# A change to a kernel

A Trainium2 kernel in Tile for eight cores. Each change is traced through the code before it is run; then its result is given, and at the end why.

## The inputs

From the reference program:

~~~python
kernel_name = 'mk_seq_postln_d1_jaxref_r8_1cb8d7'
~~~

The reference program's inputs, by name, type and shape, before any split over the cores:

~~~text
L0_attn_hidden_states: bfloat16 [4, 256, 256]
L0_attn_ln_w: bfloat16 [256]
L0_attn_ln_b: bfloat16 [256]
L0_attn_W_in: bfloat16 [256, 1288]
L0_attn_dt_bias: bfloat16 [8]
L0_attn_A_log: bfloat16 [8]
L0_attn_D: bfloat16 [8]
L0_attn_norm_w: bfloat16 [512]
L0_attn_W_out: bfloat16 [512, 256]
L0_attn_fc1_w: bfloat16 [256, 1024]
L0_attn_fc1_b: bfloat16 [1024]
L0_attn_fc2_w: bfloat16 [1024, 256]
L0_attn_fc2_b: bfloat16 [256]
L0_ffn_w_fc: bfloat16 [640, 256]
L0_ffn_w_proj: bfloat16 [256, 640]
~~~

## The kernel

This version passes the check below.

~~~python
import contextlib
import concourse.bass as bass
import concourse.tile as tile
from concourse import mybir
AF = mybir.ActivationFunctionType
OP = mybir.AluOpType
BF = mybir.dt.bfloat16
F32 = mybir.dt.float32
PSUM = bass.MemoryType.PSUM
EPS = 1e-5
def input_shard_spec():
    every = ("core_a", "core_b", "hbm")
    return {
        "L0_attn_hidden_states": (("core_a", "core_b"), None, None),
        "L0_ffn_w_fc": (every, None),
        "L0_ffn_w_proj": (every, None),
    }
def kernel(tc, ins, outs):
    nc = tc.nc
    x_in = ins["L0_attn_hidden_states"].ap()
    out = outs[0]
    V, S, G, T, Y = nc.vector, nc.scalar, nc.gpsimd, nc.tensor, nc.sync
    with contextlib.ExitStack() as st:
        sb = st.enter_context(tc.sbuf_pool(name="sb", bufs=1))
        ps = st.enter_context(tc.tile_pool(name="ps", bufs=1, space=PSUM))
        st.enter_context(tc.manual_schedule())
        def sbt(shape, dt, name):
            return sb.tile(shape, dt, name=name)
        def bank(n, name, dt=F32):
            return ps.tile([128, 512 if dt == F32 else 1024], dt, name=name, tag=f"b{n}")
        def mm(o, l, r, start=False, stop=False):
            T.matmul(o, l, r, start=start, stop=stop, skip_group_check=True)
        x2 = sbt([128, 2, 256], BF, "x2")
        W = sbt([128, 2, 776], BF, "W")
        Wz = sbt([128, 2, 512], BF, "Wz")
        F1 = sbt([128, 2, 1024], BF, "F1")
        Wo = sbt([128, 4, 256], BF, "Wo")
        F2 = sbt([128, 8, 256], BF, "F2")
        wfs = sbt([80, 256], BF, "wfs")
        wps = sbt([32, 640], BF, "wps")
        rows = sbt([128, 16], BF, "rows")
        lw = sbt([128, 128], BF, "lw")
        rowb = sbt([128, 8], BF, "rowb")
        lwb = sbt([128, 128], BF, "lwb")
        lwc = sbt([128, 128], BF, "lwc")
        rowd = sbt([128, 256], BF, "rowd")
        w_in = ins["L0_attn_W_in"].ap().rearrange("(c p) n -> p c n", p=128)
        asum = sbt([128, 2], F32, "asum")
        asums = sbt([128, 8, 2], F32, "asums")
        qloc = sbt([128, 320], BF, "qloc")
        qf = sbt([128, 2, 8, 80], BF, "qf")
        qp = sbt([128, 8, 160], BF, "qp")
        every = sbt([128, 8, 256], BF, "every")
        V.memset(lw[:], 0.0)
        V.memset(rows[:], 0.0)
        V.memset(lwb[:], 0.0)
        V.memset(rowb[:], 0.0)
        V.memset(lwc[:], 0.0)
        V.memset(rowd[:], 0.0)
        Y.dma_start(out=x2[:], in_=x_in[0].rearrange("(h p) f -> p h f", p=128))
        S.dma_start(out=lw[0:2, :], in_=ins["L0_attn_ln_w"].ap().rearrange("(k p) -> k p", p=128))
        S.dma_start(out=lw[2:4, :], in_=ins["L0_attn_ln_b"].ap().rearrange("(k p) -> k p", p=128))
        S.preload_act_table_set("natural_log_exp_and_others")
        Y.dma_start(out=wfs[:], in_=ins["L0_ffn_w_fc"].ap())
        Y.dma_start(out=wps[:], in_=ins["L0_ffn_w_proj"].ap())
        Y.dma_start(out=W[:], in_=w_in[:, :, 512:1288])
        Y.dma_start(out=Wz[:], in_=w_in[:, :, 0:512])
        Y.dma_start(out=F1[:], in_=ins["L0_attn_fc1_w"].ap().rearrange("(c p) n -> p c n", p=128))
        Y.dma_start(out=Wo[:], in_=ins["L0_attn_W_out"].ap().rearrange("(c p) n -> p c n", p=128))
        Y.dma_start(out=F2[:], in_=ins["L0_attn_fc2_w"].ap().rearrange("(c p) n -> p c n", p=128))
        onesb = sbt([128, 128], BF, "onesb")
        G.memset(onesb[:], 1.0)
        ident = sbt([128, 128], BF, "ident")
        G.affine_select(ident[:], onesb[:], pattern=[[-1, 128]], compare_op=OP.is_equal, fill=0.0,
                        base=0, channel_multiplier=1)
        G.dma_start(out=rows[0:1, 0:8], in_=ins["L0_attn_A_log"].ap().unsqueeze(0))
        G.dma_start(out=rows[0:1, 8:16], in_=ins["L0_attn_dt_bias"].ap().unsqueeze(0))
        tri = sbt([128, 128], BF, "tri")
        G.affine_select(tri[:], onesb[:], pattern=[[1, 128]], compare_op=OP.is_ge, fill=0.0,
                        base=0, channel_multiplier=-1)
        G.dma_start(out=rowb[0:1, 0:8], in_=ins["L0_attn_D"].ap().unsqueeze(0))
        G.dma_start(out=lwb[0:4, :], in_=ins["L0_attn_norm_w"].ap().rearrange("(c p) -> c p", p=128))
        G.dma_start(out=lwc[0:8, :], in_=ins["L0_attn_fc1_b"].ap().rearrange("(k p) -> k p", p=128))
        G.dma_start(out=rowd[0:1, :], in_=ins["L0_attn_fc2_b"].ap().unsqueeze(0))
        half_g = G.partition_id() % 2
        cc = st.enter_context(tc.collective(replica_groups=[list(range(8))], sems=7,
                                            shared_outs=[asums[:], qf[:], qp[:], every[:]]))
        xown = sbt([128, 256], BF, "xown")
        G.tensor_copy(xown[:], x2[:, bass.ds(half_g, 1), :].rearrange("p a f -> p (a f)"))
        epst = sbt([128, 1], F32, "epst")
        V.memset(epst[:], EPS)
        tab = sbt([128, 2], F32, "tab")
        V.memset(tab[:, 0:1], 0.0)
        V.memset(tab[:, 1:2], 1.0)
        mhalf = sbt([128, 1], F32, "mhalf")
        V.memset(mhalf[:], -0.5)
        onesf = sbt([128, 128], F32, "onesf")
        V.memset(onesf[:], 1.0)
        Sb = sbt([128, 4, 2, 64], BF, "Sb")
        V.memset(Sb[:], 0.0)
        half_v = V.partition_id() % 2
        maskn = sbt([128, 128], BF, "maskn")
        V.tensor_scalar(maskn[:], tri[:], 1.0, 30000.0, op0=OP.subtract, op1=OP.mult)
        sel0 = ident[:, 0:1].to_broadcast([128, 128])
        mask4 = maskn[:].unsqueeze(1).to_broadcast([128, 4, 128])
        sm = bank(0, "sm")
        seg = [bank(1 + g, f"seg{g}") for g in range(2)]
        pt = [bank(4, "ptp", BF), bank(3, "pto", BF)]
        wt = bank(5, "wt", BF)
        wb = bank(7, "wb")
        pd = bank(6, "pd")
        def warm(n, b):
            for _ in range(n):
                mm(b[:], ident[:], onesb[:].unsqueeze(1).to_broadcast([128, 4, 128]), start=True, stop=True)
        warm(5, wb)
        mm(pd[:, 32:40], sel0, rows[:, 0:8], start=True, stop=True)
        for g in range(2):
            mm(seg[g][:], ident[:], mask4, start=True)
        for c in range(2):
            T.transpose(wt[:, c * 80:(c + 1) * 80], wfs[:, c * 128:(c + 1) * 128], ident[0:80, 0:80])
        mm(sm[:, 112:116], lw[:], ident[:, 0:4], start=True, stop=True)
        for c in range(5):
            T.transpose(wt[:, 160 + c * 32:192 + c * 32], wps[:, c * 128:(c + 1) * 128], ident[0:32, 0:32])
        st6 = sbt([128, 2, 6], F32, "st6")
        mv1 = sbt([128, 2, 2], F32, "mv1")
        for t in range(2):
            V.bn_stats(st6[:, t, :], x2[:, t, :])
        for t in range(2):
            V.bn_aggr(mv1[:, t, :], st6[:, t, :])
        rs1 = sbt([128, 2], F32, "rs1")
        Aneg = sbt([128, 8], F32, "Aneg")
        S.activation(rs1[:], mv1[:, :, 1], AF.Ln, bias=epst[:])
        S.activation(rs1[:], rs1[:], AF.Exp, scale=-0.5)
        S.activation(Aneg[:], pd[:, 32:40], AF.Exp)
        S.preload_act_table_set("softplus")
        wT = sbt([128, 320], BF, "wT")
        xn = sbt([128, 2, 256], BF, "xn")
        for t in range(2):
            V.tensor_scalar(xn[:, t, :], x2[:, t, :], mv1[:, t, 0:1], rs1[:, t:t + 1], op0=OP.subtract, op1=OP.mult)
        lnf = sbt([128, 4], F32, "lnf")
        V.tensor_copy(lnf[:], sm[:, 112:116])
        V.tensor_reduce(asum[:], wt[:, 0:320].rearrange("p (w n) -> p w n", w=2), mybir.AxisListType.X, OP.add,
                        apply_absolute_value=True)
        for t in range(2):
            for c in range(2):
                T.transpose(pt[1][:, (t * 2 + c) * 128:(t * 2 + c + 1) * 128], xn[:, t, c * 128:(c + 1) * 128], ident[:])
        for c in range(2):
            T.transpose(pt[0][:, c * 128:(c + 1) * 128], xn[:, 0, c * 128:(c + 1) * 128], ident[:])
        mm(pd[:, 0:16], sel0, rows[:, 8:16].unsqueeze(1).to_broadcast([128, 2, 8]), start=True)
        warm(2, wb)
        hso = sbt([128, 2, 128], BF, "hso")
        hsp = sbt([128, 2, 128], BF, "hsp")
        for c in range(2):
            V.tensor_scalar(hso[:, c, :], pt[1][:, bass.ds(half_v * 256 + c * 128, 128)], lnf[:, c:c + 1], lnf[:, 2 + c:3 + c],
                            op0=OP.mult, op1=OP.add)
            S.activation(hsp[:, c, :], pt[0][:, c * 128:(c + 1) * 128], AF.Identity,
                         bias=lnf[:, 2 + c:3 + c], scale=lnf[:, c:c + 1])
        V.tensor_scalar(Aneg[:], Aneg[:], -1.0, None, op0=OP.mult)
        stri = sbt([128, 128], BF, "stri")
        V.tensor_tensor(stri[:], onesb[:], tri[:], op=OP.subtract)
        halfm = sbt([128, 1], F32, "halfm")
        V.tensor_copy(halfm[:], tab[:, bass.ds(half_v, 1)])
        V.tensor_copy(wT[:], wt[:, 0:320])
        ident2 = sbt([128, 128], BF, "ident2")
        V.tensor_scalar(ident2[:], ident[:], 2.0, None, op0=OP.mult)
        Wc = sbt([128, 2, 4, 2, 64], BF, "Wc")
        for c in range(2):
            G.tensor_copy(Wc[:, c].rearrange("p k g n -> p g k n"),
                          W[:, c, 256:768].rearrange("p (g k n) -> p g k n", g=2, k=4))
        pxb = bank(4, "pxb")
        for t in (0, 1):
            for c in range(2):
                mm(pd[:, t * 8:t * 8 + 8], (hso, hsp)[t][:, c, :], W[:, c, 768:776], stop=(t == 1 and c == 1))
        for c in range(2):
            mm(pxb[:, 256:384], hso[:, c, :], W[:, c, 0:128], start=(c == 0))
        for c in range(2):
            mm(pxb[:, 384:512], W[:, c, 128:256], hso[:, c, :])
        for c in range(2):
            mm(pxb[:, 0:256], hsp[:, c, :], W[:, c, 0:256], stop=(c == 1))
        pc = bank(7, "pc")
        for k in range(4):
            for c in range(2):
                mm(pc[:, k * 128:(k + 1) * 128], Wc[:, c, k].rearrange("p g n -> p (g n)"), hso[:, c, :],
                   start=(k == 0 and c == 0), stop=(k == 3 and c == 1))
        dt = sbt([128, 16], F32, "dt")
        S.activation(dt[:], pd[:, 0:16], AF.Softplus)
        S.preload_act_table_set("exp_and_others")
        dtA = sbt([128, 2, 8], BF, "dtA")
        V.tensor_tensor(dtA[:], dt[:].rearrange("p (t h) -> p t h", t=2),
                        Aneg[:].unsqueeze(1).to_broadcast([128, 2, 8]), op=OP.mult)
        mm(sm[:, 48:56], sel0, rowb[:], start=True)
        mm(sm[:, 56:60], lwb[:], ident[:, 0:4], stop=True)
        dtAn = sbt([128, 8], BF, "dtAn")
        V.tensor_scalar(dtAn[:], dtA[:, 0, :], -1.0, None, op0=OP.mult)
        mm(sm[:, 64:72], tri[:], dtA[:, 0, :], start=True)
        mm(sm[:, 72:80], stri[:], dtA[:, 1, :], stop=True)
        xbs = sbt([128, 512], BF, "xbs")
        V.tensor_copy(xbs[:, 256:512], pxb[:, 256:512])
        V.tensor_copy(xbs[:, 0:256], pxb[:, 0:256])
        ew = sbt([128, 16], F32, "ew")
        S.activation(ew[:], sm[:, 64:80], AF.Exp)
        Db = sbt([128, 12], F32, "Db")
        S.activation(Db[:], sm[:, 48:60], AF.Copy)
        xo = xbs[:, 256:384].rearrange("p (g q) -> p g q", g=2)
        xp = xbs[:, 0:128].rearrange("p (g q) -> p g q", g=2)
        CT = sbt([128, 4, 128], BF, "CT")
        V.tensor_copy(CT[:], pc[:].rearrange("p (k i) -> p k i", k=4))
        for g in range(2):
            for k in range(4):
                h = g * 4 + k
                mm(seg[g][:, k * 128:(k + 1) * 128], dtA[:, 0, h:h + 1].to_broadcast([128, 128]), tri[:])
            mm(seg[g][:], tri[:], dtAn[:, g * 4:g * 4 + 4].unsqueeze(2).to_broadcast([128, 4, 128]), stop=True)
        wp = sbt([128, 8], F32, "wp")
        V.scalar_tensor_tensor(wp[:], dt[:, 8:16], halfm[:], ew[:, 8:16], op0=OP.mult, op1=OP.mult)
        def headmul(eng, dst, src, sc):
            eng.tensor_tensor(dst, src.unsqueeze(2).to_broadcast([128, 2, 4, 64]),
                              sc.rearrange("p (g k) -> p g k", g=2).unsqueeze(3).to_broadcast([128, 2, 4, 64]),
                              op=OP.mult)
        th = sbt([128, 512], BF, "th")
        xdt = sbt([128, 2, 4, 64], BF, "xdt")
        headmul(G, xdt[:], xo, dt[:, 0:8])
        Dx = sbt([128, 2, 4, 64], BF, "Dx")
        headmul(G, Dx[:], xo, Db[:, 0:8])
        inc = cc.remote_dma_broadcast_einops(asums[:], asum[:], remote_sem=cc.sems[0], repeat="R p f -> S p R f")
        cc.wait_inc(cc.sems[0], inc, acquire=[asums[:]])
        xw = sbt([128, 2, 4, 64], BF, "xw")
        headmul(V, xw[:], xp, wp[:])
        pg = [bank(3, "pg0"), bank(4, "pg1")]
        L, M = [], []
        for g in range(2):
            mm(pg[g][:], xbs[g * 64:(g + 1) * 64, 384:512], CT[g * 64:(g + 1) * 64, :, :], start=True, stop=True)
            L.append(sbt([128, 512], BF, f"L{g}"))
            M.append(sbt([128, 512], BF, f"M{g}"))
        pz = bank(5, "pz")
        for c in range(2):
            mm(pz[:], hso[:, c, :], Wz[:, c, :], start=(c == 0), stop=(c == 1))
        pS = bank(7, "pS")
        mm(pS[:], xbs[:, 128:256], xw[:].rearrange("p g k q -> p (g k q)"), start=True, stop=True)
        S.activation(L[0][:], seg[0][:], AF.Exp)
        S.activation(L[1][:], seg[1][:], AF.Exp)
        S.activation(th[:], pz[:], AF.Tanh, scale=0.5)
        V.tensor_tensor(M[0][:], pg[0][:], L[0][:], op=OP.mult)
        for g in range(2):
            S.activation(Sb[g * 64:(g + 1) * 64, :, g, :],
                         pS[g * 64:(g + 1) * 64, g * 256:(g + 1) * 256].rearrange("p (k q) -> p k q", k=4), AF.Copy)
        S.preload_act_table_set("gelu_apprx_tanh_and_others")
        V.tensor_tensor(M[1][:], pg[1][:], L[1][:], op=OP.mult)
        asr = sbt([128, 2], F32, "asr")
        V.tensor_reduce(asr[:], asums[:].rearrange("p r w -> p w r"), mybir.AxisListType.X, OP.add)
        zs = sbt([128, 512], BF, "zs")
        V.scalar_tensor_tensor(zs[:], th[:], 1.0, pz[:], op0=OP.add, op1=OP.mult)
        h1 = sbt([128, 8, 128], BF, "h1")
        ph = [bank(6, "ph0"), bank(3, "ph1")]
        def fc1(b):
            mm(ph[b][:], lwc[:], ident[:, b * 4:4 + b * 4].unsqueeze(2).to_broadcast([128, 4, 128]), start=True)
            for k in range(4):
                n = b * 4 + k
                for c in range(2):
                    mm(ph[b][:, k * 128:(k + 1) * 128], F1[:, c, n * 128:(n + 1) * 128], hso[:, c, :],
                       stop=(k == 3 and c == 1))
            S.activation(h1[:, b * 4:(b + 1) * 4, :], ph[b][:].rearrange("p (k i) -> p k i", k=4), AF.Gelu_apprx_tanh)
        py = [bank(1 + g, f"py{g}") for g in range(2)]
        def intra(g):
            for k in range(4):
                mm(py[g][:, k * 64:(k + 1) * 64], M[g][:, k * 128:(k + 1) * 128], xdt[:, g, k, :], start=(k == 0))
            mm(py[g][:, 0:256], ident[:], Dx[:, g].rearrange("p k q -> p (k q)"))
        fc1(0)
        mm(sm[:, 96:98], onesf[:], asr[:], start=True, stop=True)
        po = bank(7, "po")
        for k in range(4):
            mm(po[:, k * 128:(k + 1) * 128], CT[:, k, :], Sb[:, k].rearrange("p g q -> p (g q)"),
               start=(k == 0), stop=(k == 3))
        intra(0)
        yo = sbt([128, 2, 4, 64], BF, "yo")
        V.tensor_tensor(yo[:], po[:].rearrange("p (k g q) -> p g k q", k=4, g=2),
                        ew[:, 0:8].rearrange("p (g k) -> p g k", g=2).unsqueeze(3).to_broadcast([128, 2, 4, 64]), op=OP.mult)
        intra(1)
        fc1(1)
        for g in range(2):
            mm(py[g][:, 0:256], ident[:], yo[:, g].rearrange("p k q -> p (k q)"), stop=True)
        N = 640 * 256
        thr = sbt([128, 4], F32, "thr")
        V.tensor_scalar(thr[:, 0:2], sm[:, 96:98], 0.7 / N, 0.7e-5, op0=OP.mult, op1=OP.max)
        V.tensor_scalar(thr[:, 2:4], sm[:, 96:98], -0.7 / N, -0.7e-5, op0=OP.mult, op1=OP.min)
        gt = sbt([128, 320], BF, "gt")
        lt = sbt([128, 320], BF, "lt")
        def ternary(w):
            ws = slice(w * 160, (w + 1) * 160)
            V.tensor_scalar(gt[:, ws], wT[:, ws], thr[:, w:w + 1], None, op0=OP.is_gt)
            V.tensor_scalar(lt[:, ws], wT[:, ws], thr[:, 2 + w:3 + w], None, op0=OP.is_lt)
        ternary(0)
        pm = bank(5, "pm")
        mm(pm[:, 0:256], ident2[:], xown[:], start=True)
        mm(pm[:, 0:256], sel0, rowd[:])
        for n in range(4):
            mm(pm[:, 0:256], h1[:, n, :], F2[:, n, :])
        yg = sbt([128, 512], BF, "yg")
        sq = sbt([128, 512], BF, "sq")
        ss = sbt([128, 2], F32, "ss")
        pyt = bank(4, "pyt", BF)
        for g in range(2):
            gs = slice(g * 256, (g + 1) * 256)
            V.tensor_tensor(yg[:, gs], py[g][:, 0:256], zs[:, gs], op=OP.mult)
            S.activation(sq[:, gs], yg[:, gs], AF.Square, accum_out=ss[:, g:g + 1])
            for c in range(g * 2, g * 2 + 2):
                T.transpose(pyt[:, c * 128:(c + 1) * 128], yg[:, c * 128:(c + 1) * 128], ident[:])
        for n in range(4, 8):
            mm(pm[:, 0:256], h1[:, n, :], F2[:, n, :], stop=(n == 7))
        ygT = sbt([128, 512], BF, "ygT")
        V.tensor_copy(ygT[:], pyt[:, 0:512])
        sst = sbt([128, 1], F32, "sst")
        V.tensor_scalar(sst[:], ss[:, 0:1], ss[:, 1:2], 2048 * EPS, op0=OP.add, op1=OP.add)
        V.tensor_tensor(qloc[:, 0:160], gt[:, 0:160], lt[:, 0:160], op=OP.subtract)
        ternary(1)
        V.tensor_tensor(qloc[:, 160:320], gt[:, 160:320], lt[:, 160:320], op=OP.subtract)
        rms = sbt([128, 1], F32, "rms")
        for c in range(4):
            G.tensor_scalar(Wo[:, c, :], Wo[:, c, :], Db[:, 8 + c:9 + c], 512.0 ** 0.5, op0=OP.mult, op1=OP.mult)
        G.tensor_tensor(rms[:], sst[:], mhalf[:], op=OP.pow)
        inc = cc.remote_dma_broadcast_einops(qf[:], qloc[:, 0:160].rearrange("p (c f) -> p c f", c=2),
                                             remote_sem=cc.sems[1], repeat="R p c f -> S p c R f")
        cc.wait_inc(cc.sems[1], inc, acquire=[qf[:]])
        inc = cc.remote_dma_broadcast_einops(qp[:], qloc[:, 160:320], remote_sem=cc.sems[2], repeat="R p f -> S p R f")
        cc.wait_inc(cc.sems[2], inc, acquire=[qp[:]])
        pmsb = sbt([128, 256], F32, "pmsb")
        S.activation(pmsb[:], pm[:, 0:256], AF.Copy)
        pa = bank(7, "pa")
        for c in range(4):
            mm(pa[:, 0:256], ygT[:, c * 128:(c + 1) * 128], Wo[:, c, :], start=(c == 0), stop=(c == 3))
        wb2 = bank(3, "wb2")
        warm(3, wb2)
        v = sbt([128, 256], F32, "v")
        vs = sbt([128, 1], F32, "vs")
        V.scalar_tensor_tensor(v[:], pa[:, 0:256], rms[:], pmsb[:], op0=OP.mult, op1=OP.add, accum_out=vs[:])
        vc = sbt([128, 256], BF, "vc")
        V.tensor_scalar(vc[:], v[:], 256.0, vs[:], op0=OP.mult, op1=OP.subtract)
        am = sbt([128, 2], F32, "am")
        ffs = sbt([128, 1], F32, "ffs")
        V.tensor_scalar(am[:], sm[:, 96:98], 1.0 / N, 1e-5, op0=OP.mult, op1=OP.max)
        V.tensor_scalar(ffs[:], am[:, 0:1], am[:, 0:1], am[:, 1:2], op0=OP.mult, op1=OP.mult)
        G.tensor_scalar(ffs[:], ffs[:], 2.0 ** -16, None, op0=OP.mult)
        vm = sbt([128, 1], F32, "vm")
        G.tensor_scalar(vm[:], vs[:], -1.0 / 256, None, op0=OP.mult)
        px = bank(1, "px", BF)
        for c in range(2):
            T.transpose(px[:, c * 128:(c + 1) * 128], vc[:, c * 128:(c + 1) * 128], ident[:])
        vcT = sbt([128, 2, 128], BF, "vcT")
        V.tensor_copy(vcT[:], px[:, 0:256].rearrange("p (c i) -> p c i", c=2))
        ss2 = sbt([128, 1], F32, "ss2")
        rs2 = sbt([128, 1], F32, "rs2")
        S.activation(sq[:, 0:256], v[:], AF.Square, scale=-256.0, bias=vs[:], accum_out=ss2[:])
        x1 = sbt([128, 256], F32, "x1")
        fsc = sbt([128, 1], F32, "fsc")
        G.tensor_scalar(ss2[:], ss2[:], 2.0 ** -24, EPS, op0=OP.mult, op1=OP.add)
        G.tensor_tensor(rs2[:], ss2[:], mhalf[:], op=OP.pow)
        G.tensor_scalar(fsc[:], rs2[:], rs2[:], ffs[:], op0=OP.mult, op1=OP.mult)
        G.tensor_scalar(x1[:], v[:], vm[:], rs2[:], op0=OP.add, op1=OP.mult)
        h2 = sbt([128, 5, 128], BF, "h2")
        pf = [bank(2, "pf0"), bank(6, "pf1")]
        for n in range(5):
            b, o = (0, n) if n < 2 else (1, n - 2)
            dst = pf[b][:, o * 128:(o + 1) * 128]
            for c in range(2):
                mm(dst, qf[:, c].rearrange("p r f -> p (r f)")[:, n * 128:(n + 1) * 128], vcT[:, c, :], start=(o == 0 and c == 0),
                   stop=(n in (1, 4) and c == 1))
        warm(3, wb2)
        r2 = sbt([128, 5, 128], BF, "r2")
        S.activation(r2[:, 2:5, :], pf[1][:, 0:384].rearrange("p (a b) -> p a b", a=3), AF.Relu)
        S.preload_act_table_set("natural_log_exp_and_others")
        V.tensor_scalar(r2[:, 0:2, :], pf[0][:, 0:256].rearrange("p (a b) -> p a b", a=2), 0.0, None, op0=OP.max)
        V.tensor_tensor(h2[:, 0:2, :], r2[:, 0:2, :], r2[:, 0:2, :], op=OP.mult)
        V.tensor_tensor(h2[:, 2:5, :], r2[:, 2:5, :], r2[:, 2:5, :], op=OP.mult)
        pz2 = bank(4, "pz2")
        for n in range(5):
            mm(pz2[:, 0:256], h2[:, n, :], qp[:, :, n * 32:(n + 1) * 32], start=(n == 0), stop=(n == 4))
        v2 = sbt([128, 256], F32, "v2")
        V.scalar_tensor_tensor(v2[:], pz2[:, 0:256], fsc[:], x1[:], op0=OP.mult, op1=OP.add)
        st3 = sbt([128, 6], F32, "st3")
        V.bn_stats(st3[:], v2[:])
        mv3 = sbt([128, 2], F32, "mv3")
        V.bn_aggr(mv3[:], st3[:])
        rs3 = sbt([128, 1], F32, "rs3")
        S.activation(rs3[:], mv3[:, 1:2], AF.Ln, bias=epst[:])
        S.activation(rs3[:], rs3[:], AF.Exp, scale=-0.5)
        mine = sbt([128, 256], BF, "mine")
        V.tensor_scalar(mine[:], v2[:], mv3[:, 0:1], rs3[:], op0=OP.subtract, op1=OP.mult)
        outp = out.rearrange("b (h p) f -> p (b h) f", p=128)
        Y.dma_start(out=outp[:, 0, :], in_=mine[:])
        incs = []
        for p in range(4):
            rs = slice(p * 32, (p + 1) * 32)
            incs.append(cc.remote_dma_broadcast_einops(every[rs], mine[rs, :], remote_sem=cc.sems[3 + p],
                                                       repeat="R p f -> S p R f"))
        for p in range(4):
            rs = slice(p * 32, (p + 1) * 32)
            cc.wait_inc(cc.sems[3 + p], incs[p], acquire=[every[rs]])
            (S, Y)[p % 2].dma_start(out=outp[rs, 1:8, :], in_=every[rs, 1:8, :])
~~~

## The check

Each version is built for the chip and then run in the instruction-level simulator with its race detector on. The run must end, and the outputs must be finite and agree with the reference within bounds. A version can fail by a data race, a semaphore race, a deadlock, NaN or inf, wrong values, a read of memory that it has not written, or a refusal by the build. The simulator fills memory that was never written with NaN and refuses most reads of bytes that still belong to an earlier tile. Tile gives a tile its slot at its first write; tiles of one tag take their slots in the order in which the code first writes them, while other ready work may be reordered; a deadlock over slots is found when the kernel is built.

## Change 1, to the kernel above

~~~diff
--- before.py
+++ after.py
@@ -96,8 +96,6 @@
         V.memset(mhalf[:], -0.5)
         onesf = sbt([128, 128], F32, "onesf")
         V.memset(onesf[:], 1.0)
-        Sb = sbt([128, 4, 2, 64], BF, "Sb")
-        V.memset(Sb[:], 0.0)
         half_v = V.partition_id() % 2
         maskn = sbt([128, 128], BF, "maskn")
         V.tensor_scalar(maskn[:], tri[:], 1.0, 30000.0, op0=OP.subtract, op1=OP.mult)
@@ -128,11 +126,10 @@
         for t in range(2):
             V.bn_aggr(mv1[:, t, :], st6[:, t, :])
         rs1 = sbt([128, 2], F32, "rs1")
-        Aneg = sbt([128, 8], F32, "Aneg")
+        Apos = sbt([128, 8], F32, "Apos")
         S.activation(rs1[:], mv1[:, :, 1], AF.Ln, bias=epst[:])
         S.activation(rs1[:], rs1[:], AF.Exp, scale=-0.5)
-        S.activation(Aneg[:], pd[:, 32:40], AF.Exp)
-        S.preload_act_table_set("softplus")
+        S.activation(Apos[:], pd[:, 32:40], AF.Exp)
         wT = sbt([128, 320], BF, "wT")
         xn = sbt([128, 2, 256], BF, "xn")
         for t in range(2):
@@ -155,7 +152,6 @@
                             op0=OP.mult, op1=OP.add)
             S.activation(hsp[:, c, :], pt[0][:, c * 128:(c + 1) * 128], AF.Identity,
                          bias=lnf[:, 2 + c:3 + c], scale=lnf[:, c:c + 1])
-        V.tensor_scalar(Aneg[:], Aneg[:], -1.0, None, op0=OP.mult)
         stri = sbt([128, 128], BF, "stri")
         V.tensor_tensor(stri[:], onesb[:], tri[:], op=OP.subtract)
         halfm = sbt([128, 1], F32, "halfm")
@@ -183,28 +179,34 @@
                 mm(pc[:, k * 128:(k + 1) * 128], Wc[:, c, k].rearrange("p g n -> p (g n)"), hso[:, c, :],
                    start=(k == 0 and c == 0), stop=(k == 3 and c == 1))
         dt = sbt([128, 16], F32, "dt")
-        S.activation(dt[:], pd[:, 0:16], AF.Softplus)
-        S.preload_act_table_set("exp_and_others")
+        ab = sbt([128, 16], F32, "ab")
+        V.tensor_reduce(ab[:], pd[:, 0:16].unsqueeze(2), mybir.AxisListType.X, OP.add, apply_absolute_value=True)
+        S.activation(ab[:], ab[:], AF.Exp, scale=-1.0)
+        S.activation(ab[:], ab[:], AF.Ln, bias=1.0)
+        V.scalar_tensor_tensor(dt[:], pd[:, 0:16], 0.0, ab[:], op0=OP.max, op1=OP.add)
         dtA = sbt([128, 2, 8], BF, "dtA")
-        V.tensor_tensor(dtA[:], dt[:].rearrange("p (t h) -> p t h", t=2),
-                        Aneg[:].unsqueeze(1).to_broadcast([128, 2, 8]), op=OP.mult)
+        dtAn = sbt([128, 8], BF, "dtAn")
+        V.scalar_tensor_tensor(dtA[:], dt[:].rearrange("p (t h) -> p t h", t=2), -1.0,
+                               Apos[:].unsqueeze(1).to_broadcast([128, 2, 8]), op0=OP.mult, op1=OP.mult)
+        V.tensor_tensor(dtAn[:], dt[:, 0:8], Apos[:], op=OP.mult)
+        pz = bank(5, "pz")
+        for c in range(2):
+            mm(pz[:], hso[:, c, :], Wz[:, c, :], start=(c == 0), stop=(c == 1))
         mm(sm[:, 48:56], sel0, rowb[:], start=True)
         mm(sm[:, 56:60], lwb[:], ident[:, 0:4], stop=True)
-        dtAn = sbt([128, 8], BF, "dtAn")
-        V.tensor_scalar(dtAn[:], dtA[:, 0, :], -1.0, None, op0=OP.mult)
         mm(sm[:, 64:72], tri[:], dtA[:, 0, :], start=True)
         mm(sm[:, 72:80], stri[:], dtA[:, 1, :], stop=True)
         xbs = sbt([128, 512], BF, "xbs")
-        V.tensor_copy(xbs[:, 256:512], pxb[:, 256:512])
+        S.activation(xbs[:, 256:512], pxb[:, 256:512], AF.Copy)
         V.tensor_copy(xbs[:, 0:256], pxb[:, 0:256])
         ew = sbt([128, 16], F32, "ew")
+        xo = xbs[:, 256:384].rearrange("p (g q) -> p g q", g=2)
+        xp = xbs[:, 0:128].rearrange("p (g q) -> p g q", g=2)
+        CT = sbt([128, 4, 128], BF, "CT")
+        S.activation(CT[:], pc[:].rearrange("p (k i) -> p k i", k=4), AF.Copy)
         S.activation(ew[:], sm[:, 64:80], AF.Exp)
         Db = sbt([128, 12], F32, "Db")
         S.activation(Db[:], sm[:, 48:60], AF.Copy)
-        xo = xbs[:, 256:384].rearrange("p (g q) -> p g q", g=2)
-        xp = xbs[:, 0:128].rearrange("p (g q) -> p g q", g=2)
-        CT = sbt([128, 4, 128], BF, "CT")
-        V.tensor_copy(CT[:], pc[:].rearrange("p (k i) -> p k i", k=4))
         for g in range(2):
             for k in range(4):
                 h = g * 4 + k
@@ -219,10 +221,6 @@
         th = sbt([128, 512], BF, "th")
         xdt = sbt([128, 2, 4, 64], BF, "xdt")
         headmul(G, xdt[:], xo, dt[:, 0:8])
-        Dx = sbt([128, 2, 4, 64], BF, "Dx")
-        headmul(G, Dx[:], xo, Db[:, 0:8])
-        inc = cc.remote_dma_broadcast_einops(asums[:], asum[:], remote_sem=cc.sems[0], repeat="R p f -> S p R f")
-        cc.wait_inc(cc.sems[0], inc, acquire=[asums[:]])
         xw = sbt([128, 2, 4, 64], BF, "xw")
         headmul(V, xw[:], xp, wp[:])
         pg = [bank(3, "pg0"), bank(4, "pg1")]
@@ -231,19 +229,21 @@
             mm(pg[g][:], xbs[g * 64:(g + 1) * 64, 384:512], CT[g * 64:(g + 1) * 64, :, :], start=True, stop=True)
             L.append(sbt([128, 512], BF, f"L{g}"))
             M.append(sbt([128, 512], BF, f"M{g}"))
-        pz = bank(5, "pz")
-        for c in range(2):
-            mm(pz[:], hso[:, c, :], Wz[:, c, :], start=(c == 0), stop=(c == 1))
         pS = bank(7, "pS")
-        mm(pS[:], xbs[:, 128:256], xw[:].rearrange("p g k q -> p (g k q)"), start=True, stop=True)
+        for g in range(2):
+            mm(pS[g * 64:(g + 1) * 64, 0:256], xbs[:, 128 + g * 64:192 + g * 64], xw[:, g].rearrange("p k q -> p (k q)"),
+               start=True, stop=True)
+        inc = cc.remote_dma_broadcast_einops(asums[:], asum[:], remote_sem=cc.sems[0], repeat="R p f -> S p R f")
+        cc.wait_inc(cc.sems[0], inc, acquire=[asums[:]])
+        Dx = sbt([128, 2, 4, 64], BF, "Dx")
+        headmul(G, Dx[:], xo, Db[:, 0:8])
         S.activation(L[0][:], seg[0][:], AF.Exp)
         S.activation(L[1][:], seg[1][:], AF.Exp)
+        S.preload_act_table_set("gelu_apprx_tanh_and_others")
         S.activation(th[:], pz[:], AF.Tanh, scale=0.5)
         V.tensor_tensor(M[0][:], pg[0][:], L[0][:], op=OP.mult)
-        for g in range(2):
-            S.activation(Sb[g * 64:(g + 1) * 64, :, g, :],
-                         pS[g * 64:(g + 1) * 64, g * 256:(g + 1) * 256].rearrange("p (k q) -> p k q", k=4), AF.Copy)
-        S.preload_act_table_set("gelu_apprx_tanh_and_others")
+        Sp = sbt([128, 4, 64], BF, "Sp")
+        V.tensor_copy(Sp[:], pS[:, 0:256].rearrange("p (k q) -> p k q", k=4))
         V.tensor_tensor(M[1][:], pg[1][:], L[1][:], op=OP.mult)
         asr = sbt([128, 2], F32, "asr")
         V.tensor_reduce(asr[:], asums[:].rearrange("p r w -> p w r"), mybir.AxisListType.X, OP.add)
@@ -267,12 +267,14 @@
         fc1(0)
         mm(sm[:, 96:98], onesf[:], asr[:], start=True, stop=True)
         po = bank(7, "po")
-        for k in range(4):
-            mm(po[:, k * 128:(k + 1) * 128], CT[:, k, :], Sb[:, k].rearrange("p g q -> p (g q)"),
-               start=(k == 0), stop=(k == 3))
+        for g in range(2):
+            gs = slice(g * 64, (g + 1) * 64)
+            for k in range(4):
+                mm(po[:, (g * 4 + k) * 64:(g * 4 + k + 1) * 64], CT[gs, k, :], Sp[gs, k, :], start=(g == 0 and k == 0),
+                   stop=(g == 1 and k == 3))
         intra(0)
         yo = sbt([128, 2, 4, 64], BF, "yo")
-        V.tensor_tensor(yo[:], po[:].rearrange("p (k g q) -> p g k q", k=4, g=2),
+        V.tensor_tensor(yo[:], po[:].rearrange("p (g k q) -> p g k q", g=2, k=4),
                         ew[:, 0:8].rearrange("p (g k) -> p g k", g=2).unsqueeze(3).to_broadcast([128, 2, 4, 64]), op=OP.mult)
         intra(1)
         fc1(1)
~~~

### Trace

1. The hunks, in the diff's order.
- Hunk 1 removes `Sb` and its memset.
- Hunk 2 renames `Aneg` to `Apos` (fp32 [128, 8]) and drops the softplus preload.
- Hunk 3 drops the multiplication of `Aneg` by -1.
- Hunk 4 builds `dt` from a new `ab` [128, 16] with abs, Exp, Ln and max. It rewrites `dtA` and `dtAn`, moves `pz` (tag b5) up, and moves two PSUM copies (`pxb` 256:512 and `pc`) to ScalarE.
- Hunk 5 removes `Dx` and the `asums` broadcast from their old place.
- Hunk 6 splits `pS` (b7) into two 64-partition outputs, re-adds the broadcast, its wait and `Dx`, moves the gelu preload ahead of Tanh, and replaces `Sb` by `Sp` [128, 4, 64].
- Hunk 7 writes `po` (b7) with eight K=64 matmuls and changes the view read by `yo`.

2. Names. `Sb` was read only by the old `po` loop, which now reads `Sp`. `Aneg` was read by the old `dtA` line and the negation, both replaced. `Apos` is written by `S.activation(Apos[:], pd[:, 32:40], AF.Exp)` before both of its readers. `xo` and `xp` are still defined before `headmul`. No name is left dangling.

3. Is the new softplus right? `tensor_reduce` over a size-1 axis with absolute value gives |x|. The two activations give ln(1 + exp(-|x|)), and `V.scalar_tensor_tensor(dt[:], pd[:, 0:16], 0.0, ab[:], op0=OP.max, op1=OP.add)` gives max(x, 0) plus that, which is softplus with no overflow: the exponential lies in (0, 1] and the logarithm's argument in (1, 2]. VectorE has one PSUM input, `pd`, and one SBUF input, `ab`, which is legal. Whether `bias=1.0` needs a registered constant is not visible in the printed lines.

4. Signs. `dtA` = dt · (-1) · Apos, and `dtAn` = dt · Apos for the t=0 half. Rounding to bf16 is symmetric in sign, so `dtAn` is still exactly minus `dtA[:, 0, :]`. The `seg` sums cancel as before, including on the diagonal.

5. Activation sets. Ln and Exp for `rs1`, Exp for `Apos`, then Exp and Ln for `ab` all fit `natural_log_exp_and_others`; the Identity and Copy operations in between are filler functions. Tanh now follows the gelu preload. If that set lacked tanh, the Trainium skill's page on ScalarE says that a compiler pass places a load before every activation that needs one. That would cost time, not values.

6. Can `pz` moved up deadlock on b5? The first writes on that tag run `wt`, `pz`, `pm`. Readers of `wt` are the `asum` reduce and the `wT` copy, both written earlier on VectorE and dependent only on earlier PE work. `pz` waits for them and nothing there waits for `pz`. Its later readers are `th` and `zs`, before `pm`. This closes.

7. b7 order: `wb`, `pc`, `pS`, `po`, `pa`. `pc` is read by ScalarE's CT copy, which needs only the `pc` matmuls. ScalarE runs `ab`, `ab`, `xbs`, `CT`, `ew`, `Db`. `ew` waits for `sm`, which waits for `dtA` on VectorE, which waits for `ab`, already issued. `pS` is read by `Sp`, before the first `po` write. No cycle.

8. ScalarE and VectorE both read `pxb` in b4, in disjoint columns. Reads in one bank by two engines collide on the chip, but Tile serializes same-bank pairs of two different engines within one tensor. This closes.

9. `pS`: for g=0 the output is partitions 0–63, for g=1 partitions 64–127, columns 0:256, each with K=128 and M=64. Both have `start=True`. The clear covers the bank on the quadrants written: 0–1 for the first, 2–3 for the second, so neither clears the other's bits. They are different column tiles with disjoint partitions, which may share a bank. `Sp[g*64+n, k, q]` equals the diagonal block that `Sb` used to hold, and all 128 partitions are written.

10. The broadcast and wait keep `cc.sems[0]` once each, in order, ahead of `asr`. `Dx` follows the wait on GpSimd and is read by `intra`, later on PE. Each core sends before it waits. No cycle appears.

11. `po`, by hand. g=0, k=0: lhsT `CT[0:64, 0, :]`, rhs `Sp[0:64, 0, :]`, output columns 0:64, `start=True`. g=0, k=3: columns 192:256. g=1, k=0: lhsT `CT[64:128, 0, :]`, rhs `Sp[64:128, 0, :]`, columns 256:320. g=1, k=3: columns 448:512, stop. The columns are disjoint, the single clear comes first, and later writes meet clear bits and overwrite. The new `yo` view `(g k q)` matches. The arithmetic is right.

12. Are the g=0 and g=1 groups safe together in that bank? g=0 occupies array rows 0–63 and g=1 rows 64–127: two different row tiles. Every one of the eight matmuls has M=128, so all four quadrants of bank 7 are written by both tiles. The pair that meets is g=0, k=3 followed directly by g=1, k=0.

13. What orders that pair? Between two TensorE instructions Tile gives queue order only. The Trainium skill's page on PSUM says that different row tiles cannot access the same bank at the same time, that software must synchronize them, and that such writes from row tiles of one tiling mode into one bank × quadrant raise a collision (measured at 4 or more fp32 columns per matmul). Here each has 64 columns. The TensorE page says that disjoint row groups run concurrently, with starts about 4 ns apart. Disjoint columns do not help, since the rule goes by bank and quadrant.

14. Does another K=64 pair share the pattern? `pg[0]` and `pg[1]` use rows 0–63 and 64–127 but write b3 and b4, separate banks. The `wfs` and `wps` transposes into `wt` both start at row 0, so their row groups overlap. The old `po` matmuls were K=128 through the block-diagonal `Sb`, a single row tile. The change therefore introduces the only place where disjoint row tiles write one bank.

15. Weighing. Values, names, slots, semaphores and table sets close. What remains is `CT[gs, k, :]` with `Sp[gs, k, :]` into the single `po` bank: g=0, k=3 against g=1, k=0, with no wait between them. Nothing in the printed code orders them, and the issue order is the same on every schedule. The uncertainty is whether the race detector models concurrency between row tiles; the values alone would agree with the reference. The forecast is a PSUM bank conflict reported at `po`.

Verdict before the run: it fails with a data race (chance of passing: 36 in 100).

### Result

The version failed with a data race.

~~~text
concourse.bass_interp.WorkerRaceCondition: Worker process crashed during simulation: 1 (exit code 1), 2 (exit code 1), 3 (exit code 1), 4 (exit code 1), 5 (exit code 1), 6 (exit code 1), 7 (exit code 1), 8 (exit code 1)
Worker 1 raised bass_rust.PsumBankConflict: PSUM bank conflict (core 0): PE WRITE(po_344) and the earlier PE WRITE(po_344) both use PSUM bank 6, partitions 0-31, and nothing orders them: the earlier instruction is PE instruction #153 and engine PE is only synchronized with PE instructions through #126. PSUM collision: two Tensor Engine matmuls from different row tiles (stationary operands at SBUF partitions 0 and 64, tiling mode 64x128) write the same PSUM bank quadrant (partitions 0-127 and 0-127) without ordering. The PE array runs different row tiles of one tiling mode concurrently; on trn2 [cut]
Prior Instruction I-348 :  PE Matmult out=[dt.float32@po_344_set+192:[[512, 128], [1, 64]]] in=[dt.bfloat16@Sp_321_set+192:[[256, 64], [1, 64]], dt.bfloat16@CT_279_set+384:[[512, 64], [1, 128]]] start_tensor_calc=False stop_tensor_calc=False tile_size=(64, 128) tile_position=(0, 0) ldweights=False  layer=timed_kernel
Current Instruction I-349 :  PE Matmult out=[dt.float32@po_344_set+256:[[512, 128], [1, 64]]] in=[dt.bfloat16@Sp_321_set+16384:[[256, 64], [1, 64]], dt.bfloat16@CT_279_set+32768:[[512, 64], [1, 128]]] start_tensor_calc=False stop_tensor_calc=False tile_size=(64, 128) tile_position=(64, 0) ldweights=False  layer=timed_kernel
Prior Instruction Traceback:
File "kernel.py", line 273, in kernel
mm(po[:, (g * 4 + k) * 64:(g * 4 + k + 1) * 64], CT[gs, k, :], Sp[gs, k, :], start=(g == 0 and k == 0),
File "kernel.py", line 32, in mm
T.matmul(o, l, r, start=start, stop=stop, skip_group_check=True)
~~~

## Trying a fix

Steps 12 and 13 found it: I-348 (`Sp`/`CT` rows 0–63, column +192) and I-349 (rows 64–127, column +256) write `po_344`, PSUM bank 6, unordered, from tile positions (0, 0) and (64, 0). Each row tile needs its own bank; tag b4 is free between `pg1` and `pyt`.

~~~diff
--- before.py
+++ after.py
@@ -267,14 +267,14 @@
         fc1(0)
         mm(sm[:, 96:98], onesf[:], asr[:], start=True, stop=True)
-        po = bank(7, "po")
+        po = [bank(7, "po0"), bank(4, "po1")]
         for g in range(2):
             gs = slice(g * 64, (g + 1) * 64)
             for k in range(4):
-                mm(po[:, (g * 4 + k) * 64:(g * 4 + k + 1) * 64], CT[gs, k, :], Sp[gs, k, :], start=(g == 0 and k == 0),
-                   stop=(g == 1 and k == 3))
+                mm(po[g][:, k * 64:(k + 1) * 64], CT[gs, k, :], Sp[gs, k, :], start=(k == 0), stop=(k == 3))
         intra(0)
         yo = sbt([128, 2, 4, 64], BF, "yo")
-        V.tensor_tensor(yo[:], po[:].rearrange("p (g k q) -> p g k q", g=2, k=4),
-                        ew[:, 0:8].rearrange("p (g k) -> p g k", g=2).unsqueeze(3).to_broadcast([128, 2, 4, 64]), op=OP.mult)
+        for g in range(2):
+            V.tensor_tensor(yo[:, g], po[g][:, 0:256].rearrange("p (k q) -> p k q", k=4),
+                            ew[:, g * 4:g * 4 + 4].unsqueeze(2).to_broadcast([128, 4, 64]), op=OP.mult)
         intra(1)
         fc1(1)
~~~

Each bank now receives one row tile, with its own `start` and `stop`. On b4, `po1` waits for `M[1]` to read `pg1`, which needs no `po`; `pyt` follows `yo` through `py` and `yg`. Tag b7 keeps its order, so no slot cycle appears. The two `yo` products fill every column. The remaining risk is a later fault that the stopped simulation never reached, such as a tolerance or semaphore problem; none is visible in the code. Chance of passing: 88 in 100.

The patched version passed the check.

The run confirms that giving each row tile a bank of its own ends the conflict and that values, slots and semaphores pass with it; the patched version was not run on a chip. This cures the fault and keeps the split K=64 matmuls. It needs two products for `yo` in place of one, and makes the first `po1` write wait until `M[1]` has read `pg1`. The sentence that each row tile needs its own bank is stricter than the rule: a wait between the two row tiles' writes into one bank would satisfy it too. No like pair is left to mend.

## Why change 1 failed

The deciding rule is on the Trainium skill's PSUM page: different row tiles of one tiling mode may not write one bank quadrant at the same time, and software must order them. Before the change, the K=128 matmuls over the zero-padded `Sb` formed one row tile, for which queue order was enough. A chip would be harmed too: the same page measures such a pairing as error 1004 at 4 or more fp32 columns.

The trace in hindsight. The forecast was right, for the right cause; steps 11 to 14 decide it and hold, apart from one name: step 12's "bank 7" is the tag `b7`, which the message places in PSUM bank 6. Step 10 misplaces the wait: `cc.wait_inc` by default holds no engine, and the later read of `asums[:]` for `asr` waits for the count, so `Dx` on GpSimd is not held by it; its finding of no cycle stands. The result settles step 15's doubt: the detector does model row tiles. Step 3's open point on `bias=1.0` was no build refusal, since the version reached simulation. Step 8 leans on Tile's serialization, and step 5 on the table-load pass; the patched version keeps those lines and passes.

To carry over. When a change splits a full-height matmul into ones whose operands start at different SBUF partitions (here 0 and 64), check that no two of those row tiles of one tiling mode write the same PSUM bank and quadrant without a wait or an explicit drain, however disjoint their columns.
